# A change to a kernel

A Trainium2 kernel in raw Bass. Each change is traced through the code before it is run; then its result is given, and at the end why.

## The inputs

From the reference program:

~~~python
kernel_name = 'mk_xattn_ffn_d1_seqx_r8_72e220'
~~~

The reference program's inputs, by name, type and shape:

~~~text
x: float32 [64, 64, 128]
ctx_1024: float32 [64, 64, 128]
mask_BxS2_ff1: float32 [64, 64]
L0_xattn_wq: float32 [128, 128]
L0_xattn_wk: float32 [128, 128]
L0_xattn_wv: float32 [128, 128]
L0_xattn_ln_gamma: float32 [128]
L0_xattn_ln_beta: float32 [128]
L0_xattn_dense_w: float32 [128, 128]
L0_xattn_dense_b: float32 [128]
L0_ffn_ln1_g: float32 [128]
L0_ffn_ln1_b: float32 [128]
L0_ffn_ln2_g: float32 [128]
L0_ffn_ln2_b: float32 [128]
L0_ffn_Wq: float32 [128, 128]
L0_ffn_bq: float32 [128]
L0_ffn_Wk: float32 [128, 128]
L0_ffn_bk: float32 [128]
L0_ffn_Wv: float32 [128, 128]
L0_ffn_bv: float32 [128]
L0_ffn_Wp: float32 [128, 128]
L0_ffn_bp: float32 [128]
L0_ffn_gate_W: float32 [128, 8]
L0_ffn_gate_b: float32 [8]
L0_ffn_exp_W1: float32 [8, 128, 512]
L0_ffn_exp_b1: float32 [8, 512]
L0_ffn_exp_W2: float32 [8, 512, 128]
L0_ffn_exp_b2: float32 [8, 128]
~~~

## The kernel

This version passes the check below. Parts that the changes do not touch are left out, as marked.

~~~python
from contextlib import ExitStack
import concourse.bass as bass
from concourse import mybir
ALU = mybir.AluOpType
ACT = mybir.ActivationFunctionType
AX = mybir.AxisListType
F32 = mybir.dt.float32
F32R = mybir.dt.float32r
BF16 = mybir.dt.bfloat16
U32 = mybir.dt.uint32
I32 = mybir.dt.int32
P = 128
# ... lines 13 to 17 left out
def xattn_attention_moe(nc: bass.Bass, a, out):
    B, S, D = a["x"].shape
    HEADS = 16
    HD = D // HEADS
    TILES = B * S // P
    T = 4
    N = T * P
    GROUPS = TILES // T
    E, _, H = a["L0_ffn_exp_W1"].shape
    CH = H // P
# ... lines 28 to 31 left out
    TOKENS = B * S
    ROW = D + 2
    FIRST = 6
    BLOCKS = (2 * TOKENS + E * (P - 1)) // P
    SURE = -((E * (P - 1) - 2 * FIRST * N) // P)
    WHOLE = (2 * FIRST * N + E * (P - 1)) // P
    PART_BLOCKS = (SURE, BLOCKS - SURE)
    RESULTS_AT = WHOLE + 5
    LAST, PREV = GROUPS - 1, GROUPS - 2
# ... lines 41 to 51 left out
    with ExitStack() as ctx:
        def sb(name, shape, dt=F32):
            return ctx.enter_context(nc.sbuf_tensor(name, shape, dt))
        def lanes(name, shape, dt=F32):
            return [sb(f"{name}{u}", shape, dt) for u in LANES]
        def sems(names):
            return [ctx.enter_context(nc.semaphore(n)) for n in names.split()]
        bank = [ctx.enter_context(nc.psum_tensor(f"bank{k}", [P, 512], F32)) for k in range(8)]
        score_bank, probT_bank, pv_bank, front_bank, end_bank = bank[0:2], bank[2], bank[3], bank[4:7], bank[7]
        ident = sb("ident", [P, P])
# ... lines 62 to 73 left out
        before = sb("before", [P, P], BF16)
# ... lines 75 to 95 left out
        cols = sb("cols", [P, 8])
# ... lines 97 to 107 left out
        xa = place[5][:, 2, :, :]
# ... lines 109 to 134 left out
        x1 = lanes("x1", [P, T, D])
# ... lines 136 to 158 left out
        acc = sb("acc", [P, GROUPS, T, D])
# ... lines 160 to 180 left out
        jumped = sb("jumped", [1, max(PART_BLOCKS), 2 * E])
        second = sb("second", [1, BLOCKS])
        tail_of = sb("tail_of", [1, E], I32)
        block_e = sb("block_e", [1, BLOCKS])
        block_r = sb("block_r", [1, BLOCKS])
        expert_of = sb("expert_of", [1, BLOCKS], I32)
        row_of = sb("row_of", [1, BLOCKS], I32)
        w2 = sb("w2", [P, E, CH, D])
        b1 = sb("b1", [P, E, CH])
# ... lines 190 to 196 stand in the diff
        first = [places[:, i // 2, 2 * (i % 2) + j, :, :] for i in range(GROUPS) for j in range(2)]
        (w_loaded, wx_loaded, moe_loaded, stored, setup, ident_ok, consts, w_ready, zeroed, centred, blank_ok,
# ... lines 199 to 204 left out
         s_ps, mx_ok, sm_ps, p_ok, pT_ps, pT_ok, pv_ps, y_ok, yT_ps, yT_ok, f_ps, xa_ok, res_ok, a_var, a_rstd,
         aoff_ok, a_ok, copied_ok, aT2_ps, h2T_ok, lg_ps, lg_ok, topi_ok, dl_ok, e_ok, gate_step, picked_ok,
         rank_ps, rank_ok, slot_step, slot_ok, seen_ok, count_ps, tails_ok, blanked, table, table_ok,
         rT_ps, rT_ok, mid_ps, mid_ok, y2_ps, y2_ok, back_ok, out_ok, bias_ok) = sems(
# ... lines 209 to 215 left out
            "s_ps mx_ok sm_ps p_ok pT_ps pT_ok pv_ps y_ok yT_ps yT_ok f_ps xa_ok res_ok a_var a_rstd "
            "aoff_ok a_ok copied_ok aT2_ps h2T_ok lg_ps lg_ok topi_ok dl_ok e_ok gate_step picked_ok "
            "rank_ps rank_ok slot_step slot_ok seen_ok count_ps tails_ok blanked table table_ok "
            "rT_ps rT_ok mid_ps mid_ok y2_ps y2_ok back_ok out_ok bias_ok")
        au_ps, att_ok, aT_ps, aT_ok = (au0_ps, au1_ps), (att0_ok, att1_ok), (aT0_ps, aT1_ps), (aT0_ok, aT1_ok)
        c_loaded = sems("c_loaded0 c_loaded1")
        x_loaded = sems("x_loaded0 x_loaded1")
# ... lines 223 to 229 stand in the diff
            return v.rearrange("(p o) -> p o", o=1)
        def row(v):
# ... lines 232 to 240 left out
        G1, B1, G2, B2, BQ, BK, GX, BX = (slice(i, i + 1) for i in range(8))
# ... lines 242 to 263 left out
        result_dram = nc.dram_tensor("result_rows", (PAIRS, D), F32, kind="Internal").ap()
        result_v = result_dram.rearrange("(j g p t) d -> g j p t d", j=2, g=GROUPS, t=T)
# ... lines 266 to 274 left out
        with nc.Block() as block:
            @block.sync
            def _(sp):
                def load(u, group):
                    sp.dma_start(x_sb[u][:, :, :], x_v[group]).then_inc(x_loaded[u], 16)
                    sp.dma_start(c_sb[u][:, :, :], ctx_v[group]).then_inc(c_loaded[u], 16)
                    sp.dma_start(em[u][:, :], em_v[group], allow_slow_non_contiguous=True).then_inc(m_loaded[u], 16)
# ... lines 282 to 290 left out
                sp.dma_start(spare_v, blank[:, :].unsqueeze(1).broadcast_to([P, GROUPS, ROW])).then_inc(moe_loaded, 16)
# ... lines 292 to 304 left out
                def blank_tail(e):
                    sp.wait_ge(tails_ok, 1)
                    tail = sp.value_load(tail_of[0:1, e:e + 1], min_val=e * REGION, max_val=e * REGION + TOKENS)
                    sp.dma_start(sorted_dram[bass.ds(tail, P), :], blank[:, :]).then_inc(blanked, 16)
                def wait_part(p):
                    for u in LANES:
                        sp.wait_ge(scattered[u], (FIRST, GROUPS)[p] // 2 * 2 * T * 16)
# ... lines 312 to 314 left out
                def load_block(i, expert, place_of):
# ... lines 316 to 318 left out
                    sp.dma_start(rows[s][:, :], sorted_dram[bass.ds(place_of, P), :]).then_inc(row_loaded[s], 16)
                    if i >= 4:
                        sp.wait_ge(mid_ps, 2 * i - 6)
                    sp.dma_start(w1[s % 4][:, :], a["L0_ffn_exp_W1"][bass.ds(expert, 1)].rearrange("o p h -> (o p) h"))\
                      .then_inc(w1_loaded[s % 4], 16)
                def load_results(g):
                    for j in range(2):
                        sp.dma_start(first[2 * g + j], result_v[g][j]).then_inc(row_loaded[g], 16)
                for i in range(BLOCKS):
# ... lines 328 to 330 left out
                    if i == PART_BLOCKS[0]:
                        wait_part(1)
                    if chunk(i):
                        experts = table_part(mybir.EngineType.SP, expert_of, i, E - 1)
# ... lines 335 to 342 stand in the diff
                    load_results(g)
                sp.wait_ge(stored, 16 * GROUPS)
            @block.tensor
            def _(pe):
# ... lines 347 to 355 left out
                def context_T(k):
                    u = k % 2
                    pe.wait_ge(c_loaded[u], (k // 2 + 1) * 16)
                    if k >= 1:
                        pe.wait_ge(xT_ok, k)
                    if k >= AHEAD:
                        pe.wait_ge(rank_ok, k - AHEAD + 1)
# ... lines 363 to 491 left out
                def subtract_max(k, n):
                    pe.wait_ge(mx_ok, k * UNITS + n + 1)
                    pe.matmul(score_bank[n % 2][:, :], neg_ident[:, :],
                              mx[:, n % 2, :].unsqueeze(2).broadcast_to([P, HG, S]),
                              start=False, stop=True, skip_group_check=True).then_inc(sm_ps, 1)
# ... lines 497 to 503 left out
                def probs_values(k, n):
# ... lines 505 to 508 left out
                    if n % 2 == 0 and k * T + t >= 1:
                        pe.wait_ge(y_ok, k * T + t)
# ... lines 511 to 514 left out
                                         pT[:, j, :], vbd[u][:, t, :, hp, :], start=True, stop=True)
                    last.then_inc(pv_ps, 1)
# ... lines 517 to 523 stand in the diff
                    transposes(end_bank, y[k % 2]).then_inc(yT_ps, 1)
                def project_out(k):
                    pe.wait_ge(yT_ok, k + 1)
# ... lines 527 to 532 stand in the diff
                    lg = end_bank[:, 0:T * E].rearrange("p (t e) -> p t e", t=T)
                    pe.matmul(lg, ones_row[:, :], over_t(gb_row[:, :]), start=True, stop=True)
                    for t in range(T):
                        last = pe.matmul(lg[:, t, :], hgT[:, t, :], gate_w[:, :], start=False, stop=True,
                                         skip_group_check=True)
                    last.then_inc(lg_ps, 1)
                def ranks(k):
                    pe.wait_ge(picked_ok, k + 1)
                    pe.wait_ge(seen_ok, k + 1)
                    pe.wait_ge(lg_ok, k + 1)
                    rk = end_bank[:, 0:T * E].rearrange("p (t e) -> p t e", t=T)
                    pe.matmul(rk, before[:, :], picked[:, :, :], start=True, stop=True)
                    for n in range(1, T):
                        pe.matmul(rk[:, n:T, :], ones_bf[:, :], picked[:, 0:T - n, :], start=False, stop=True,
                                  skip_group_check=True)
                    pe.matmul(rk, ones_bf[:, :], over_t(seen_bf[:, :]), start=False, stop=True,
                              skip_group_check=True).then_inc(rank_ps, 1)
                def count_rows(p):
# ... lines 551 to 563 stand in the diff
                    pe.wait_ge(w1_loaded[s % 4], (i // 4 + 1) * 16)
                    if i >= 2:
# ... lines 566 to 572 stand in the diff
                    s = i % RING
                    if i >= 2:
                        pe.wait_ge(y2_ok, i - 1)
                    for c in range(CH):
                        pe.wait_ge(mid_ok, CH * i + c + 1)
                        last = pe.matmul(result[s % 2][:, 0:D], mid[s % 2][:, c, :],
                                         w2[:, bass.ds(expert, 1), c, :].rearrange("p o d -> p (o d)"),
                                         start=c == 0, stop=c == CH - 1)
                    last.then_inc(y2_ps, 1)
                def blocks(low, high):
                    for i in range(low, high):
                        if i == PART_BLOCKS[0]:
                            pe.wait_ge(table_ok, 2)
                        if chunk(i):
# ... lines 587 to 594 stand in the diff
                    if b - 4 in ALL:
                        probs_T(b - 4, 2)
                        probs_values(b - 4, 1)
                        scores(b - 4, 5)
                        probs_T(b - 4, 3)
                        probs_values(b - 4, 2)
                        subtract_max(b - 4, 4)
                    if b - 5 in ALL:
                        a_T(b - 5)
# ... lines 604 to 712 left out
                probs_values(PREV, 5)
                scores(LAST, 0)
                subtract_max(PREV, 7)
# ... lines 716 to 718 left out
                subtract_max(LAST, 0)
                probs_values(PREV, 6)
# ... lines 721 to 777 stand in the diff
                F0, F1, F2 = front_bank
# ... lines 779 to 797 left out
                def square_k(k):
# ... lines 799 to 801 left out
                    A(sq[:, 1, :], F1[:, :], ACT.Square).then_inc(sqk_ok, 1)
                def square_q(k):
# ... lines 804 to 806 left out
                    A(sq[:, 0, :], F2[:, :], ACT.Square).then_inc(sqq_ok, 1)
                def square_v(k):
# ... lines 809 to 811 left out
                    A(sq[:, 2, :], F0[:, :], ACT.Square).then_inc(sqv_ok, 1)
                def q_relu(k):
# ... lines 814 to 816 left out
                    A(qp[:, :], F2[:, :], ACT.Relu, bias=cols[:, BX], scale=cols[:, GX]).then_inc(qr_ok, 1)
# ... lines 818 to 823 left out
                def square_o(k):
# ... lines 825 to 827 left out
                    A(o_sq[:, :], F1[:, :], ACT.Square).then_inc(o2_ok, 1)
                def z_normal(k, tiles=range(T)):
                    u = k % 2
                    act.wait_ge(zoff_ok, k + 1)
                    if k >= 2:
                        act.wait_ge(xa_ok, k - 1)
                    for t in tiles:
                        last = A(zed[u][:, t, :], x1[u][:, t, :], ACT.Identity, bias=z_off[:, t:t + 1], scale=z_rs[:, t:t + 1])
                    if T - 1 in tiles:
                        last.then_inc(z_ok, 1)
                def copy_hT(k):
# ... lines 839 to 841 left out
                    A(h1T[:, :, :], t4(F0[:, :]), ACT.Identity, bias=cols[:, B1], scale=cols[:, G1]).then_inc(hT_ok, 1)
# ... lines 843 to 858 left out
                def exp_scores(k, n):
# ... lines 860 to 862 left out
                    A(pr[:, n % 2, :], score_bank[n % 2][:, :], ACT.Exp).then_inc(p_ok, 1)
# ... lines 864 to 871 left out
                def a_normal(k, tiles=range(T)):
                    u = k % 2
                    act.wait_ge(aoff_ok, k + 1)
                    if k >= 2:
                        act.wait_ge(scattered[u], k // 2 * 2 * T * 16)
                    for t in tiles:
                        last = A(send[u][:, t, 0, 0:D], xa[:, t, :], ACT.Identity, bias=e_off[:, t:t + 1], scale=e_rs[:, t:t + 1])
                    if T - 1 in tiles:
                        last.then_inc(a_ok, 1)
                def copy_h2T(k):
                    act.wait_ge(aT2_ps, k + 1)
                    A(hgT[:, :, :], t4(end_bank[:, :]), ACT.Identity, bias=cols[:, B2], scale=cols[:, G2])\
                        .then_inc(h2T_ok, 1)
                def second_copy(k):
                    act.wait_ge(a_ok, k + 1)
                    nc.scalar.copy(send[k % 2][:, :, 1, 0:D], send[k % 2][:, :, 0, 0:D]).then_inc(copied_ok, 1)
# ... lines 888 to 894 stand in the diff
                        act.wait_ge(y2_ps, i - 1)
                    for c in range(CH):
                        if c % 2 == 0:
                            act.wait_ge(mid_ps, 2 * i + c // 2 + 1)
                        A(mid[s][:, c, :], hidden[2 * s + c // 2][:, c % 2 * P:c % 2 * P + P], ACT.Gelu,
                          bias=b1[:, bass.ds(expert, 1), c]).then_inc(mid_ok, 1)
                def blocks(low, high):
                    for i in range(low, high):
                        if i == 0:
                            act.wait_ge(table_ok, 1)
                            act.wait_ge(moe_loaded, (2 * E + 2) * 16)
                        if i == PART_BLOCKS[0]:
                            act.wait_ge(table_ok, 2)
                        if chunk(i):
                            held["experts"], held["at"] = table_part(mybir.EngineType.Activation, expert_of, i, E - 1), i
                        gelu(i, held["experts"][i - held["at"]])
                held = {}
                def beat(b):
# ... lines 913 to 973 left out
                    if b - 1 in ALL:
# ... lines 975 to 981 stand in the diff
                for b in range(GROUPS + 2):
# ... lines 983 to 985 left out
                exp_scores(LAST, 0)
# ... lines 987 to 1027 stand in the diff
                for n in range(1, 2 * FIRST):
                    load_results(n // 2, n % 2)
                    if RESULTS_AT + n - 1 < BLOCKS:
                        blocks(RESULTS_AT + n - 1, RESULTS_AT + n)
# ... lines 1032 to 1034 left out
            def _(pool):
                G = nc.gpsimd
# ... lines 1037 to 1060 left out
                def head_masks():
# ... lines 1062 to 1068 left out
                    G.memset(ones_row[:, :], 1.0).then_inc(consts, 1)
# ... lines 1070 to 1092 left out
                def square_mask(k):
                    u = k % 2
                    pool.wait_ge(m_loaded[u], (k // 2 + 1) * 16)
                    if k >= 1:
                        pool.wait_ge(rsv_ok, k)
                    G.tensor_tensor(em2[:, :], em[u][:, :], em[u][:, :], ALU.mult).then_inc(em2_ok, 1)
# ... lines 1099 to 1103 left out
                def shift_x(k):
                    u = k % 2
                    pool.wait_ge(x_loaded[u], (k // 2 + 1) * 16)
# ... lines 1107 to 1110 left out
                    G.tensor_tensor(xpb[:, :, :], x_sb[u][:, :, :], over_t(beta_b[:, :]), ALU.add).then_inc(xpb_ok, 1)
# ... lines 1112 to 1120 left out
                def values(k):
                    pool.wait_ge(vn_ok, k + 1)
                    G.tensor_tensor(vp[:, :, :], vp[:, :, :], over_t(gamma_b[:, :]), ALU.mult).then_inc(value_step, 1)
                    pool.wait_ge(value_step, k + 1)
                    G.tensor_tensor(vp[:, :, :], vp[:, :, :], vb[:, :, :], ALU.add).then_inc(vp_ok, 1)
# ... lines 1126 to 1136 left out
                def z_bias(k):
                    pool.wait_ge(z_ok, k + 1)
                    G.tensor_tensor(zed[k % 2][:, :, :], zed[k % 2][:, :, :], over_t(bp_b[:, :]), ALU.add).then_inc(zb_ok, 1)
                def head_keys(k, n):
                    u, t = k % 2, n // 2
                    if n == 1:
                        pool.wait_ge(kf_ok, k + 1)
                    if k * UNITS + n >= 2:
                        pool.wait_ge(s_ps, k * UNITS + n - 1)
                    G.tensor_tensor(km[n % 2][:, :, :],
                                    kb[u][:, n % 2, t * S:t * S + S].unsqueeze(1).broadcast_to([P, HG, S]),
                                    head8[:, :].unsqueeze(2).broadcast_to([P, HG, S]), ALU.mult).then_inc(km_ok, 1)
# ... lines 1149 to 1157 stand in the diff
                        pool.wait_ge(slot_ok, k + 1)
                        pool.wait_ge(copied_ok, k + 1)
                    j, t = n // T, n % T
                    G.indirect_dma_start(
                        out=sorted_dram, out_offset=bass.IndirectOffsetOnAxis(ap=slot_u[u][:, j, t:t + 1], axis=0),
                        in_=send[u][:, t, j, :], in_offset=None).then_inc(scattered[u], 16)
                def scatter_two(k, half_tiles):
                    for n in range(2 * half_tiles, 2 * half_tiles + 2):
                        scatter(k, n)
                def blocks(low, high):
                    for i in range(low, high):
                        s = i % RING
                        pool.wait_ge(back_ok, i + 1)
                        G.indirect_dma_start(
                            out=result_dram, out_offset=bass.IndirectOffsetOnAxis(ap=rows[s][:, D:D + 1].bitcast(U32), axis=0),
                            in_=back[s % 4][:, :], in_offset=None, bounds_check=PAIRS - 1, oob_is_err=False).then_inc(returned[s], 16)
                def beat(b):
# ... lines 1175 to 1220 left out
                    if b - 4 in ALL:
                        scatter_two(b - 4, 3)
                for b in range(GROUPS + 1):
                    beat(b)
                head_keys(LAST, 1)
                z_bias(PREV)
# ... lines 1227 to 1269 stand in the diff
                F0, F1, F2 = front_bank
                def moments(src, st, out):
                    for t in range(T):
                        V.bn_stats(st[:, t, :], src[:, t, :])
                    dve.drain()
# ... lines 1275 to 1279 left out
                def x_moments(k):
                    u = k % 2
                    dve.wait_ge(x_loaded[u], (k // 2 + 1) * 16)
                    moments(x_sb[u], stats, mv)
                    dve.drain()
# ... lines 1285 to 1290 left out
                def centre_weights():
# ... lines 1292 to 1295 left out
                    V.tensor_scalar(neg_ident[:, :], ident[:, :], -1.0, None, ALU.mult).then_inc(centred, 1)
                    dve.wait_ge(centred, 1)
                    V.tensor_scalar(w_sum[:, :], w_sum[:, :], -1.0 / D, None, ALU.mult)
                    V.tensor_scalar(db_sum[:, :], db_sum[:, :], -1.0 / D, None, ALU.mult).then_inc(centred, 1)
# ... lines 1300 to 1313 left out
                def mask_columns(k):
# ... lines 1315 to 1319 left out
                    dve.wait_ge(m_loaded[u], (k // 2 + 1) * 16)
                    V.tensor_tensor(emb[:, :, :], em[u][:, :].unsqueeze(2).broadcast_to([P, T, BPT]),
                                    batch2[:, :].unsqueeze(1).broadcast_to([P, T, BPT]), ALU.mult).then_inc(emb_ok, 1)
                def sum_k(k):
                    dve.wait_ge(sqk_ok, k + 1)
                    V.tensor_reduce(ss[:, T:2 * T], t4(sq[:, 1, :]), AX.X, ALU.add)
                    dve.drain()
                    V.tensor_scalar(ve[:, T:2 * T], ss[:, T:2 * T], 1.0 / D, EPS_A, ALU.mult, ALU.add).then_inc(ssk_ok, 1)
                def sum_q(k):
                    dve.wait_ge(sqq_ok, k + 1)
                    V.tensor_reduce(ss[:, 0:T], t4(sq[:, 0, :]), AX.X, ALU.add)
                    dve.drain()
                    V.tensor_scalar(ve[:, 0:T], ss[:, 0:T], 1.0 / D, EPS_A, ALU.mult, ALU.add).then_inc(ssq_ok, 1)
                def sum_v(k):
                    dve.wait_ge(sqv_ok, k + 1)
                    V.tensor_reduce(ss[:, 2 * T:3 * T], t4(sq[:, 2, :]), AX.X, ALU.add)
                    dve.drain()
                    V.tensor_scalar(ve[:, 2 * T:3 * T], ss[:, 2 * T:3 * T], 1.0 / D, EPS_A, ALU.mult, ALU.add).then_inc(ssv_ok, 1)
                def key_scale(k):
                    if k == 0:
                        dve.wait_ge(w_loaded, 16 * len(other_weights))
                        V.tensor_scalar(bq_scaled[:, :], cols[:, BQ], SCALE, None, ALU.mult).then_inc(bias_ok, 1)
# ... lines 1342 to 1421 left out
                def residual_moments(k):
                    dve.wait_ge(x1_ok, k + 1)
                    moments(x1[k % 2], x1_stats, x1_mv)
                    dve.drain()
                    V.tensor_scalar(h_ve[:, :], x1_mv[:, :, 1], 1.0 + EPS_X, EPS_X * EPS_X, ALU.mult, ALU.add)
                    V.tensor_scalar(z_ve[:, :], x1_mv[:, :, 1], EPS_X, None, ALU.add).then_inc(z_var, 1)
                def h_normal(k):
# ... lines 1429 to 1431 left out
                    for t in range(T):
                        V.tensor_scalar(hn[:, t, :], x1[k % 2][:, t, :], x1_mv[:, t, 0:1], h_rs[:, t:t + 1],
                                        ALU.subtract, ALU.mult).then_inc(h_ok, 1)
# ... lines 1435 to 1439 left out
                def unit0_keys(k):
# ... lines 1441 to 1443 left out
                    V.tensor_tensor(km[0][:, :, :], kb[k % 2][:, 0, 0:S].unsqueeze(1).broadcast_to([P, HG, S]),
                                    head8[:, :].unsqueeze(2).broadcast_to([P, HG, S]), ALU.mult).then_inc(km0_ok, 1)
# ... lines 1446 to 1462 left out
                def attended(k, t):
# ... lines 1464 to 1469 left out
                    dve.drain()
# ... lines 1471 to 1475 left out
                    last.then_inc(y_ok, 1)
                def add_residual(k):
                    dve.wait_ge(f_ps, k + 1)
                    dve.wait_ge(zb_ok, k + 1)
                    if k >= 1:
                        dve.wait_ge(res_ok, k)
                        dve.wait_ge(a_ok, k)
                    V.tensor_tensor(xa[:, :, :], t4(end_bank[:, :]), zed[k % 2][:, :, :], ALU.add).then_inc(xa_ok, 1)
# ... lines 1484 to 1486 left out
                def a_stats(k):
                    dve.wait_ge(xa_ok, k + 1)
                    for t in range(T):
                        V.bn_stats(e_stats[:, t, :], xa[:, t, :])
                def a_variances(k):
                    dve.drain()
                    for t in range(T):
                        V.bn_aggr(e_mv[:, t, :], e_stats[:, t, :])
                    dve.drain()
                    V.tensor_scalar(e_ve[:, :], e_mv[:, :, 1], EPS_X, None, ALU.add).then_inc(a_var, 1)
                def a_offset(k):
                    dve.wait_ge(a_rstd, k + 1)
                    offset(e_off[:, :], e_mv[:, :, 0], e_rs[:, :]).then_inc(aoff_ok, 1)
                def copy_logits(k):
                    dve.wait_ge(lg_ps, k + 1)
# ... lines 1502 to 1512 stand in the diff
                def gates(k):
                    u = k % 2
# ... lines 1515 to 1524 left out
                def weights(k):
                    u = k % 2
                    dve.wait_ge(e_ok, k + 1)
                    for j in range(2):
                        V.tensor_scalar(send_w[u][:, :, j], dlt[:, :], (-0.5, 0.5)[j], 0.5, ALU.mult, ALU.add)
                def slots(k):
                    u = k % 2
                    dve.wait_ge(rank_ps, k + 1)
                    V.tensor_tensor(rank[:, :, :], end_bank[:, 0:T * E].rearrange("p (t e) -> p t e", t=T),
                                    over_t(region[:, :]), ALU.add).then_inc(rank_ok, 1)
                    V.tensor_reduce(added[:, :], picked[:, :, :].rearrange("p t e -> p e t"), AX.X, ALU.add).then_inc(slot_step, 1)
                    V.tensor_scalar(row0[:, :, :], row0[:, :, :], float(N), None, ALU.add)
                    dve.wait_ge(rank_ok, k + 1)
                    V.tensor_tensor(hot[:, :, :, :].rearrange("p j t e -> p j (t e)"),
                                    hot[:, :, :, :].rearrange("p j t e -> p j (t e)"),
                                    rank[:, :, :].rearrange("p t e -> p (t e)").unsqueeze(1).broadcast_to([P, 2, T * E]),
                                    ALU.mult).then_inc(slot_step, 1)
# ... lines 1542 to 1551 left out
                def tails():
                    dve.drain()
                    V.tensor_tensor(tail_of[:, :], counts[:, :], region[0:1, :], ALU.add).then_inc(tails_ok, 1)
                def blocks_in(dst, low, compare):
                    dve.drain()
                    V.tensor_tensor(full[:, :, :], counts[:, :].unsqueeze(2).broadcast_to([1, E, T * GROUPS]),
                                    steps128[:, low:low + T * GROUPS].unsqueeze(1).broadcast_to([1, E, T * GROUPS]), compare)
                    dve.drain()
# ... lines 1560 to 1564 left out
                def add_up(lengths, n):
                    V.tensor_tensor(part_sum[:, 0:n, 0:n], lengths.unsqueeze(1).broadcast_to([1, n, n]),
                                    upto[:, 0:n, 0:n], ALU.mult)
                    dve.drain()
                    V.tensor_reduce(last_block[:, 0:n], part_sum[:, 0:n, 0:n], AX.X, ALU.add)
                    dve.drain()
                def pass_ends(n, m):
                    V.tensor_tensor(past[:, 0:n, 0:m], block_i[:, 0:n].unsqueeze(2).broadcast_to([1, n, m]),
                                    last_block[:, 0:m].unsqueeze(1).broadcast_to([1, n, m]), ALU.is_ge)
                    dve.drain()
                def count_passed(n, m):
                    V.tensor_tensor(jumped[:, 0:n, 0:m], past[:, 0:n, 0:m], jump[:, 0:m].unsqueeze(1).broadcast_to([1, n, m]),
                                    ALU.mult)
                    V.tensor_reduce(block_e[:, 0:n], past[:, 0:n, 0:m], AX.X, ALU.add)
                    dve.drain()
                def add_jumps(n, m):
                    V.tensor_reduce(block_r[:, 0:n], jumped[:, 0:n, 0:m], AX.X, ALU.add)
                def whole_ends():
                    dve.drain()
                    V.tensor_scalar(jump[:, 0:E], whole[:, :], -float(P), float(REGION), ALU.mult, ALU.add)
                    add_up(whole[:, :], E)
                def first_table():
                    add_jumps(SURE, E)
                    V.tensor_scalar(expert_of[:, 0:SURE], block_e[:, 0:SURE], float(E - 1), None, ALU.min)
                    dve.drain()
                    V.scalar_tensor_tensor(out=row_of[:, 0:SURE], in0=block_i[:, 0:SURE], scalar=float(P),
                                           in1=block_r[:, 0:SURE], op0=ALU.mult, op1=ALU.add).then_inc(table_ok, 1)
                def segments():
                    dve.drain()
# ... lines 1594 to 1598 left out
                    dve.drain()
                    V.tensor_tensor(whole[:, :], taken[:, 1:E + 1], taken[:, 0:E], ALU.subtract)
                    dve.drain()
# ... lines 1602 to 1604 left out
                    dve.drain()
                    V.tensor_tensor(apart[:, :], start_row[:, 1:2 * E + 1], start_row[:, 0:2 * E], ALU.subtract)
                def second_lengths():
                    dve.drain()
                    V.tensor_tensor(length[:, E:2 * E], n_blocks[:, :], begun[:, :], ALU.subtract)
                    dve.drain()
# ... lines 1611 to 1613 left out
                def second_table():
                    n = BLOCKS - SURE
                    add_jumps(n, 2 * E)
                    dve.drain()
                    V.tensor_scalar(second[:, 0:n], block_e[:, 0:n], float(E), -float(E), ALU.is_ge, ALU.mult)
                    dve.drain()
                    V.scalar_tensor_tensor(out=expert_of[:, SURE:BLOCKS], in0=block_e[:, 0:n], scalar=float(2 * E - 1),
                                           in1=second[:, 0:n], op0=ALU.min, op1=ALU.add)
                    V.tensor_scalar(block_r[:, 0:n], block_r[:, 0:n], start_row[:, 0:1], None, ALU.add)
                    dve.drain()
                    V.scalar_tensor_tensor(out=row_of[:, SURE:BLOCKS], in0=block_i[:, 0:n], scalar=float(P),
                                           in1=block_r[:, 0:n], op0=ALU.mult, op1=ALU.add).then_inc(table_ok, 1)
# ... lines 1626 to 1635 stand in the diff
                    V.tensor_tensor(plain[s % 2][:, :], result[s % 2][:, 0:D],
                                    b2[:, bass.ds(expert, 1), :].rearrange("p o d -> p (o d)"), ALU.add).then_inc(y2_ok, 1)
                    dve.wait_ge(y2_ok, i + 1)
                    if i >= 4:
# ... lines 1640 to 1663 stand in the diff
                        self_values(b - 3)
# ... lines 1665 to 1755 left out
                score_max(LAST, 2)
# ... lines 1757 to 1785 stand in the diff
                a_stats(LAST)
                blocks(5, 6)
# ... lines 1788 to 1822 stand in the diff
        'L0_ffn_bp', 'L0_ffn_gate_W', 'L0_ffn_gate_b', 'L0_ffn_exp_W1', 'L0_ffn_exp_b1', 'L0_ffn_exp_W2',
# ... lines 1824 to 1839 left out
~~~

## The check

Each version is built for the chip and then run in the instruction-level simulator with its race detector on. The run must end, and the outputs must be finite and agree with the reference within bounds. A version can fail by a data race, a semaphore race, a deadlock, NaN or inf, wrong values, a read of memory that it has not written, or a refusal by the build. The simulator fills memory that was never written with NaN and refuses most reads of bytes that still belong to an earlier tile.

## Change 1, to the kernel above

~~~diff
--- before.py
+++ after.py
@@ -190,7 +190,7 @@
         b2 = sb("b2", [P, E, D])
         w1 = [sb(f"w1_{i}", [P, H]) for i in range(4)]
         rows = [sb(f"rows{i}", [P, ROW]) for i in range(RING)]
-        hT = lanes("hT", [P, P])
+        hT = [sb(f"hT{i}", [P, P]) for i in range(4)]
         mid = lanes("mid", [P, CH, P])
         plain = lanes("plain", [P, D])
         back = [sb(f"back{i}", [P, D]) for i in range(4)]
@@ -223,7 +223,7 @@
         m_loaded = sems("m_loaded0 m_loaded1")
         scattered = sems("scattered0 scattered1")
         w1_loaded = sems("w1_loaded0 w1_loaded1 w1_loaded2 w1_loaded3")
-        y_loaded = sems("y_loaded0 y_loaded1")
+        y_loaded = x_loaded + c_loaded + m_loaded
         row_loaded = sems(" ".join(f"row_loaded{i}" for i in range(RING)))
         returned = sems(" ".join(f"returned{i}" for i in range(RING)))
         def col(v):
@@ -335,8 +335,8 @@
                         places_of = table_part(mybir.EngineType.SP, row_of, i, SPARE + (GROUPS - 1) * P)
                         at = i
                     load_block(i, experts[i - at], places_of[i - at])
-                    if 0 <= i - (PART_BLOCKS[0] - E - 3) < E:
-                        blank_tail(i - (PART_BLOCKS[0] - E - 3))
+                    if 0 <= i - (PART_BLOCKS[0] - E - 1) < E:
+                        blank_tail(i - (PART_BLOCKS[0] - E - 1))
                 for s in range(RING):
                     sp.wait_ge(returned[s], ((BLOCKS - 1 - s) // RING + 1) * 16)
                 for g in range(FIRST, GROUPS):
@@ -517,7 +517,9 @@
                 def y_T(k):
                     pe.wait_ge(y_ok, (k + 1) * T)
                     pe.wait_ge(xT_ok, min(k + AHEAD, GROUPS))
-                    if k >= 1:
+                    if k == LAST:
+                        pe.wait_ge(xa_ok, k)
+                    elif k >= 1:
                         pe.wait_ge(rank_ok, k)
                     if k == FIRST:
                         pe.wait_ge(table, 1)
@@ -527,6 +529,10 @@
                     per_tile(end_bank, yT, wf[:, 3, :]).then_inc(f_ps, 1)
                 def a_T(k):
                     pe.wait_ge(a_ok, k + 1)
+                    if k == PREV:
+                        pe.wait_ge(xa_ok, GROUPS)
+                    elif k == LAST:
+                        pe.wait_ge(rank_ok, k)
                     transposes(end_bank, send[k % 2][:, :, 0, 0:D]).then_inc(aT2_ps, 1)
                 def gate_logits(k):
                     pe.wait_ge(h2T_ok, k + 1)
@@ -551,13 +557,13 @@
                     pe.wait_ge(seen_ok, (FIRST + 1, GROUPS + 1)[p])
                     pe.wait_ge(rank_ok, (FIRST, GROUPS)[p])
                     pe.matmul(end_bank[0:1, 0:E], ones_bf[:, 0:1], seen_bf[:, :], start=True, stop=True).then_inc(count_ps, 1)
-                turned, hidden, result = bank[0], (bank[2], bank[4], bank[5], bank[6]), (bank[1], bank[3])
+                turned, hidden, result = bank[0], (bank[5], bank[6], bank[2], bank[4]), (bank[1], bank[3])
                 def rows_T(i):
                     s = i % RING
                     pe.wait_ge(row_loaded[s], (i // RING + 1) * 16)
-                    if i >= 1:
-                        pe.wait_ge(rT_ok, i)
-                    pe.transpose(turned[:, 0:P], rows[s][:, 0:D], ident[:, :]).then_inc(rT_ps, 1)
+                    if i >= 2:
+                        pe.wait_ge(rT_ok, i - 1)
+                    pe.transpose(turned[:, i % 2 * P:i % 2 * P + P], rows[s][:, 0:D], ident[:, :]).then_inc(rT_ps, 1)
                 def middle(i):
                     s = i % RING
                     pe.wait_ge(rT_ok, i + 1)
@@ -566,7 +572,7 @@
                         pe.wait_ge(mid_ok, CH * (i - 1))
                     for c in range(CH):
                         last = pe.matmul(hidden[2 * (s % 2) + c // 2][:, c % 2 * P:c % 2 * P + P],
-                                         w1[s % 4][:, c * P:c * P + P], hT[s % 2][:, :], start=True, stop=True)
+                                         w1[s % 4][:, c * P:c * P + P], hT[s % 4][:, :], start=True, stop=True)
                         if c % 2:
                             last.then_inc(mid_ps, 1)
                 def output(i, expert):
@@ -587,8 +593,8 @@
                             held["experts"], held["at"] = table_part(mybir.EngineType.PE, expert_of, i, E - 1), i
                         if i + 1 < BLOCKS:
                             middle(i + 1)
-                        if i + 2 < BLOCKS:
-                            rows_T(i + 2)
+                        if i + 3 < BLOCKS:
+                            rows_T(i + 3)
                         output(i, held["experts"][i - held["at"]])
                 held = {}
                 def beat(b):
@@ -721,57 +727,62 @@
                 probs_T(PREV, 7)
                 probs_values(PREV, 7)
                 probs_T(LAST, 0)
+                subtract_max(LAST, 1)
                 scores(LAST, 2)
-                subtract_max(LAST, 1)
                 y_T(PREV)
                 probs_T(LAST, 1)
+                probs_values(LAST, 0)
+                subtract_max(LAST, 2)
                 scores(LAST, 3)
-                subtract_max(LAST, 2)
-                probs_values(LAST, 0)
                 project_out(PREV)
                 probs_T(LAST, 2)
+                probs_values(LAST, 1)
+                subtract_max(LAST, 3)
                 scores(LAST, 4)
-                subtract_max(LAST, 3)
-                probs_values(LAST, 1)
                 probs_T(LAST, 3)
+                probs_values(LAST, 2)
+                subtract_max(LAST, 4)
                 scores(LAST, 5)
-                subtract_max(LAST, 4)
-                probs_values(LAST, 2)
                 probs_T(LAST, 4)
+                probs_values(LAST, 3)
+                subtract_max(LAST, 5)
                 scores(LAST, 6)
-                subtract_max(LAST, 5)
-                probs_values(LAST, 3)
-                a_T(PREV)
                 probs_T(LAST, 5)
+                probs_values(LAST, 4)
+                subtract_max(LAST, 6)
                 scores(LAST, 7)
-                subtract_max(LAST, 6)
-                probs_values(LAST, 4)
-                gate_logits(PREV)
                 probs_T(LAST, 6)
+                probs_values(LAST, 5)
                 subtract_max(LAST, 7)
-                probs_values(LAST, 5)
                 pe.wait_ge(table_ok, 1)
                 pe.wait_ge(moe_loaded, (2 * E + 2) * 16)
+                rows_T(0)
+                rows_T(1)
                 probs_T(LAST, 7)
                 probs_values(LAST, 6)
-                rows_T(0)
-                ranks(PREV)
+                middle(0)
+                rows_T(2)
                 probs_values(LAST, 7)
-                middle(0)
-                rows_T(1)
                 blocks(0, 1)
+                pe.wait_ge(y_ok, GROUPS * T)
                 y_T(LAST)
                 blocks(1, 3)
                 project_out(LAST)
-                blocks(3, 11)
+                blocks(3, 6)
+                a_T(PREV)
+                blocks(6, 8)
+                gate_logits(PREV)
+                blocks(8, 12)
+                ranks(PREV)
+                blocks(12, 14)
                 a_T(LAST)
-                blocks(11, 13)
+                blocks(14, 16)
                 gate_logits(LAST)
-                blocks(13, 17)
+                blocks(16, 20)
                 ranks(LAST)
-                blocks(17, 20)
+                blocks(20, 23)
                 count_rows(1)
-                blocks(20, BLOCKS)
+                blocks(23, BLOCKS)
             @block.scalar
             def _(act):
                 A = nc.scalar.activation
@@ -888,7 +899,7 @@
                 def tanh_gap(k):
                     act.wait_ge(dl_ok, k + 1)
                     A(dlt[:, :], dlt[:, :], ACT.Tanh, scale=0.5).then_inc(e_ok, 1)
-                hidden = (bank[2], bank[4], bank[5], bank[6])
+                hidden = (bank[5], bank[6], bank[2], bank[4])
                 def gelu(i, expert):
                     s = i % 2
                     if i >= 2:
@@ -975,7 +986,7 @@
                         square_v(b - 1)
                         copy_xT(b - 1)
                 def load_results(g, j):
-                    act.dma_start(first[2 * g + j], result_v[g][j]).then_inc(y_loaded[g // 3], 16)
+                    act.dma_start(first[2 * g + j], result_v[g][j]).then_inc(y_loaded[g], 16)
                 def store(g):
                     act.wait_ge(out_ok, g + 1)
                     act.dma_start(out_v[g], acc[:, g, :, :]).then_inc(stored, 16)
@@ -987,41 +998,46 @@
                 copy_pT(PREV, 7)
                 copy_pT(LAST, 0)
                 exp_scores(LAST, 1)
-                z_normal(LAST, (0, 1))
                 copy_yT(PREV)
                 copy_pT(LAST, 1)
                 exp_scores(LAST, 2)
-                z_normal(LAST, (2, 3))
+                z_normal(LAST, (0, 1))
                 copy_pT(LAST, 2)
                 exp_scores(LAST, 3)
+                z_normal(LAST, (2, 3))
                 copy_pT(LAST, 3)
                 exp_scores(LAST, 4)
-                a_normal(PREV, (0, 1))
                 copy_pT(LAST, 4)
-                a_normal(PREV, (2, 3))
                 exp_scores(LAST, 5)
                 copy_pT(LAST, 5)
-                copy_h2T(PREV)
                 exp_scores(LAST, 6)
-                second_copy(PREV)
                 copy_pT(LAST, 6)
                 exp_scores(LAST, 7)
                 A(ahead[:, :], ahead[:, :], ACT.Gelu)
                 copy_pT(LAST, 7)
-                tanh_gap(PREV)
-                blocks(0, 2)
+                blocks(0, 1)
+                a_normal(PREV, (0, 1))
+                blocks(1, 2)
+                a_normal(PREV, (2, 3))
+                blocks(2, 3)
                 copy_yT(LAST)
-                blocks(2, 10)
+                blocks(3, 5)
+                second_copy(PREV)
+                blocks(5, 8)
+                copy_h2T(PREV)
+                blocks(8, 10)
                 a_normal(LAST, (0, 1))
                 blocks(10, 11)
                 a_normal(LAST, (2, 3))
-                blocks(11, 13)
+                blocks(11, 12)
+                tanh_gap(PREV)
+                blocks(12, 13)
+                second_copy(LAST)
+                blocks(13, 16)
                 copy_h2T(LAST)
-                blocks(13, 14)
-                second_copy(LAST)
-                blocks(14, 16)
+                blocks(16, 19)
                 tanh_gap(LAST)
-                blocks(16, RESULTS_AT)
+                blocks(19, RESULTS_AT)
                 for s in range(RING):
                     act.wait_ge(returned[s], ((WHOLE - s) // RING + 1) * 16)
                 load_results(0, 0)
@@ -1149,9 +1165,11 @@
                 def a_scale(k):
                     pool.wait_ge(a_var, k + 1)
                     inv_sqrt(e_rs[:, :], e_ve[:, :], T).then_inc(a_rstd, 1)
-                def keep_residual(k):
+                def keep_residual(k, tiles=slice(0, T)):
                     pool.wait_ge(xa_ok, k + 1)
-                    G.tensor_tensor(acc[:, k, :, :], x1[k % 2][:, :, :], xa[:, :, :], ALU.add).then_inc(res_ok, 1)
+                    last = G.tensor_tensor(acc[:, k, tiles, :], x1[k % 2][:, tiles, :], xa[:, tiles, :], ALU.add)
+                    if tiles.stop == T:
+                        last.then_inc(res_ok, 1)
                 def scatter(k, n):
                     u = k % 2
                     if n == 0:
@@ -1227,43 +1245,34 @@
                 head_keys(LAST, 2)
                 head_keys(LAST, 3)
                 scatter_two(PREV - 1, 0)
-                scatter(PREV - 1, 2)
+                scatter_two(PREV - 1, 1)
                 head_keys(LAST, 4)
-                scatter(PREV - 1, 3)
-                scatter(PREV - 1, 4)
+                scatter_two(PREV - 1, 2)
                 head_keys(LAST, 5)
-                scatter(PREV - 1, 5)
-                scatter(PREV - 1, 6)
+                scatter_two(PREV - 1, 3)
                 head_keys(LAST, 6)
+                z_bias(LAST)
+                head_keys(LAST, 7)
                 a_scale(PREV)
-                head_keys(LAST, 7)
+                pool.wait_ge(aoff_ok, PREV + 1)
                 keep_residual(PREV)
-                scatter(PREV - 1, 7)
-                z_bias(LAST)
-                scatter(PREV, 0)
-                blocks(0, 1)
-                scatter(PREV, 1)
-                blocks(1, 2)
-                scatter(PREV, 2)
-                blocks(2, 3)
-                scatter(PREV, 3)
-                blocks(3, 4)
-                scatter(PREV, 4)
-                blocks(4, 6)
+                blocks(0, 6)
                 a_scale(LAST)
-                blocks(6, 7)
-                scatter(PREV, 5)
-                blocks(7, 8)
-                scatter(PREV, 6)
-                blocks(8, 9)
-                scatter(PREV, 7)
-                blocks(9, 10)
-                keep_residual(LAST)
-                blocks(10, 19)
+                blocks(6, 10)
+                keep_residual(LAST, slice(0, 1))
+                blocks(10, 11)
+                keep_residual(LAST, slice(1, 2))
+                blocks(11, 12)
+                keep_residual(LAST, slice(2, 3))
+                blocks(12, 13)
+                keep_residual(LAST, slice(3, T))
+                for n in range(2 * T):
+                    scatter(PREV, n)
+                    blocks(13 + n, 14 + n)
                 for n in range(2 * T):
                     scatter(LAST, n)
-                    blocks(19 + n, 20 + n)
-                blocks(19 + 2 * T, BLOCKS)
+                    blocks(21 + n, 22 + n)
+                blocks(29, BLOCKS)
             @block.vector
             def _(dve):
                 V = nc.vector
@@ -1502,11 +1511,15 @@
                     V.tensor_copy(logits[:, :, :], end_bank[:, 0:T * E].rearrange("p (t e) -> p t e", t=T))\
                         .then_inc(lg_ok, 1)
                 def top_two(k):
+                    best(k)
+                    places_of_best(k)
+                def best(k):
                     dve.wait_ge(lg_ok, k + 1)
                     for t in range(T):
                         V.max(top[:, t, :], logits[:, t, :])
                     dve.drain()
                     V.tensor_tensor(dlt[:, :], top[:, :, 1], top[:, :, 0], ALU.subtract).then_inc(dl_ok, 1)
+                def places_of_best(k):
                     for t in range(T):
                         last = V.max_index(topi[:, t, :], top[:, t, :], logits[:, t, :])
                     last.then_inc(topi_ok, 1)
@@ -1626,10 +1639,10 @@
                 turned, result = bank[0], (bank[1], bank[3])
                 def turn(i):
                     dve.wait_ge(rT_ps, i + 1)
-                    if i >= 2:
-                        dve.wait_ge(mid_ps, 2 * i - 2)
-                    V.tensor_scalar(hT[i % 2][:, :], turned[:, 0:P], cols[:, G2], cols[:, B2], ALU.mult, ALU.add)\
-                        .then_inc(rT_ok, 1)
+                    if i >= 4:
+                        dve.wait_ge(mid_ps, 2 * i - 6)
+                    V.tensor_scalar(hT[i % 4][:, :], turned[:, i % 2 * P:i % 2 * P + P], cols[:, G2], cols[:, B2],
+                                    ALU.mult, ALU.add).then_inc(rT_ok, 1)
                 def weigh(i, expert):
                     s = i % RING
                     dve.wait_ge(y2_ps, i + 1)
@@ -1640,24 +1653,23 @@
                         dve.wait_ge(returned[(i - 4) % RING], ((i - 4) // RING + 1) * 16)
                     V.tensor_scalar(back[s % 4][:, :], plain[s % 2][:, :], rows[s][:, D + 1:D + 2], None, ALU.mult)\
                         .then_inc(back_ok, 1)
-                def add_results(g):
+                def add_result(g, j):
                     if g < FIRST:
-                        dve.wait_ge(y_loaded[g // 3], 32 * 3)
+                        dve.wait_ge(y_loaded[g], GROUPS // 2 * 16 + 32)
                     else:
                         dve.wait_ge(row_loaded[g], ((BLOCKS - 1 - g) // RING + 1) * 16 + 32)
                     dve.wait_ge(res_ok, g + 1)
-                    V.tensor_tensor(acc[:, g, :, :], acc[:, g, :, :], first[2 * g], ALU.add)
-                    dve.drain()
-                    V.tensor_tensor(acc[:, g, :, :], acc[:, g, :, :], first[2 * g + 1], ALU.add).then_inc(out_ok, 1)
+                    dve.drain()
+                    last = V.tensor_tensor(acc[:, g, :, :], acc[:, g, :, :], first[2 * g + j], ALU.add)
+                    if j == 1:
+                        last.then_inc(out_ok, 1)
                 def blocks(low, high):
                     for i in range(low, high):
                         if chunk(i):
                             held["experts"], held["at"] = table_part(mybir.EngineType.DVE, expert_of, i, E - 1), i
-                        if i + 2 < BLOCKS:
-                            turn(i + 2)
+                        if i + 3 < BLOCKS:
+                            turn(i + 3)
                         weigh(i, held["experts"][i - held["at"]])
-                        if i >= BLOCKS - 3:
-                            add_results(i - BLOCKS + 3)
                 held = {}
                 def beat(b):
                     if b - 3 in ALL:
@@ -1757,29 +1769,25 @@
                 whole_blocks()
                 score_max(LAST, 3)
                 whole_ends()
-                add_residual(PREV)
                 attended(LAST, 0)
                 score_max(LAST, 4)
-                a_stats(PREV)
-                a_variances(PREV)
+                pass_ends(SURE, E)
+                count_passed(SURE, E)
                 score_max(LAST, 5)
-                pass_ends(SURE, E)
-                a_offset(PREV)
+                first_table()
                 attended(LAST, 1)
                 score_max(LAST, 6)
-                count_passed(SURE, E)
-                first_table()
+                add_residual(PREV)
+                a_stats(PREV)
                 score_max(LAST, 7)
-                copy_logits(PREV)
-                top_two(PREV)
+                a_variances(PREV)
                 attended(LAST, 2)
-                gates(PREV)
                 dve.wait_ge(moe_loaded, (2 * E + 2) * 16)
                 turn(0)
-                weights(PREV)
-                slots(PREV)
+                turn(1)
+                a_offset(PREV)
+                turn(2)
                 attended(LAST, 3)
-                turn(1)
                 blocks(0, 4)
                 add_residual(LAST)
                 blocks(4, 5)
@@ -1788,35 +1796,51 @@
                 a_variances(LAST)
                 blocks(6, 8)
                 a_offset(LAST)
-                blocks(8, 10)
+                blocks(8, 9)
+                copy_logits(PREV)
+                best(PREV)
+                blocks(9, 10)
+                places_of_best(PREV)
+                blocks(10, 11)
+                gates(PREV)
+                blocks(11, 12)
+                weights(PREV)
+                blocks(12, 13)
+                slots(PREV)
+                blocks(13, 14)
                 begun_blocks(0)
-                blocks(10, 11)
+                blocks(14, 15)
                 segments()
-                blocks(11, 14)
+                blocks(15, 17)
                 copy_logits(LAST)
-                top_two(LAST)
-                blocks(14, 15)
+                best(LAST)
+                blocks(17, 18)
+                places_of_best(LAST)
+                blocks(18, 19)
                 gates(LAST)
-                blocks(15, 17)
+                blocks(19, 20)
                 weights(LAST)
-                blocks(17, 18)
+                blocks(20, 21)
                 slots(LAST)
-                blocks(18, 21)
+                blocks(21, 24)
                 take_counts(1)
                 tails()
-                blocks(21, 22)
+                blocks(24, 25)
                 begun_blocks(1)
-                blocks(22, 23)
+                blocks(25, 26)
                 second_lengths()
-                blocks(23, 24)
+                blocks(26, 27)
                 pass_ends(BLOCKS - SURE, 2 * E)
-                blocks(24, 25)
+                blocks(27, 28)
                 count_passed(BLOCKS - SURE, 2 * E)
-                blocks(25, 26)
+                blocks(28, 29)
                 second_table()
-                blocks(26, BLOCKS)
-                for g in range(3, GROUPS):
-                    add_results(g)
+                blocks(29, BLOCKS - 6)
+                for n in range(6):
+                    add_result(n // 2, n % 2)
+                    blocks(BLOCKS - 6 + n, BLOCKS - 5 + n)
+                for n in range(6, 2 * GROUPS):
+                    add_result(n // 2, n % 2)
 _INS = ['x', 'ctx_1024', 'mask_BxS2_ff1', 'L0_xattn_wq', 'L0_xattn_wk', 'L0_xattn_wv', 'L0_xattn_ln_gamma',
         'L0_xattn_ln_beta', 'L0_xattn_dense_w', 'L0_xattn_dense_b', 'L0_ffn_ln1_g', 'L0_ffn_ln1_b', 'L0_ffn_ln2_g',
         'L0_ffn_ln2_b', 'L0_ffn_Wq', 'L0_ffn_bq', 'L0_ffn_Wk', 'L0_ffn_bk', 'L0_ffn_Wv', 'L0_ffn_bv', 'L0_ffn_Wp',
~~~

### Trace

**Step 1. Hunks in order.**
- `hT` grows from 2 tiles to 4 (+1 KiB per partition).
- `y_loaded` becomes the six semaphores of `x_loaded + c_loaded + m_loaded`.
- `blank_tail` moves two blocks later on SP.
- `y_T(LAST)` waits `xa_ok`; `a_T` gains waits for PREV and LAST.
- `hidden` is permuted to banks 5, 6, 2, 4. `rows_T` writes alternate 128-column halves of `bank[0]` with the looser wait `rT_ok >= i - 1`. `middle` reads `hT[s % 4]`; `rows_T` runs three blocks ahead.
- The PE, ACT, Pool and DVE tails are reordered around `end_bank`, `xa`, `send`, `picked` and `dlt`.
- `load_results` increments `y_loaded[g]`; `keep_residual` takes tile slices; `top_two` is split.
- `turn` reads the alternating half and waits `mid_ps >= 2i - 6`; `add_result(g, j)` is interleaved with the last blocks.

**Step 2. Shared load semaphores.** `load(u, group)` adds 16 per group to lane u, so each lane's input total is `GROUPS // 2 * 16`. Two result loads add 32, and `add_result` waits for exactly that sum, for j = 0 too. Can a result increment meet an input wait? ACT issues result loads after `returned` covers block WHOLE. Since WHOLE is past SURE, those blocks need `wait_part(1)`, hence all groups scattered and every input load consumed. The list has six entries and FIRST is 6, so the indices fit.

**Step 3. hT ring.** `turn(4)` rewrites `hT[0]`, last read by `middle(0)`. Its wait is `mid_ps >= 2`, and `middle(0)` adds 2. `turn(7)` waits for 8, after `middle(3)`. The readers use `s % 4` with `s = i % RING`; RING's definition is omitted, but the passing code pairs `w1[s % 4]` with the SP wait `2 * i - 6`, which fits a multiple of four.

**Step 4. `end_bank` order.** PE order is project_out(PREV), y_T(LAST), project_out(LAST), a_T(PREV), gate_logits(PREV), ranks(PREV), a_T(LAST).
- y_T(LAST) waits `xa_ok >= LAST`, so the PREV residual has been read.
- a_T(PREV) waits `xa_ok >= GROUPS`, so the LAST residual has been read.
- ranks(PREV) waits `lg_ok`; a_T(LAST) waits `rank_ok >= LAST`; count_rows waits for its rank count.
Each write follows the previous reader.

**Step 5. Do the tails deadlock?** add_residual(LAST) follows DVE block 3 and needs project_out(LAST), after PE block 2. That needs ACT's copy_yT(LAST), after gelu 2, and y_T(LAST), after PE block 0. a_T(PREV), after PE block 5, then gets its `xa_ok`. copy_h2T(PREV) follows gelu 7, gate_logits(PREV) follows PE block 7, and copy_logits(PREV) follows DVE block 8. gates(PREV) follows block 10, ranks(PREV) sits before PE block 12, slots(PREV) follows DVE block 12, and Pool's scatter(PREV, 0) precedes its block 13. DVE block 12 needs only the return of block 8. No cycle appears. For LAST, ranks precedes PE block 20, gates follows DVE block 18, slots follows block 20, and Pool scatters before block 21.

**Step 6. `xa`, `e_rs`, `send`.** add_residual(LAST) overwrites `xa` only after `res_ok` and `a_ok` reach LAST. Those come from keep_residual(PREV) and a_normal(PREV), both ahead of it. a_scale(LAST) waits for `a_var`, downstream of that same `a_ok`, so `e_rs` is free. The four keep_residual slices increment at the last; each Pool core processes its share in order, so that completion covers the earlier slices.

**Step 7. Permuted banks.** middle(0) now writes banks 5 and 6 before probs_values(LAST, 7), while `probT_bank`, bank 2, is first rewritten by middle(1), after that unit's transposed probabilities were needed. result[1] is bank 3; y_T(LAST) precedes output(1) and waits for `y_ok` of the last tile. The front banks' final readers are partly in omitted lines.

**Step 8. `bank[0]`, first trips.** The writer is `pe.transpose(turned[:, i % 2 * P:i % 2 * P + P], ...)`, incrementing `rT_ps`. The reader is `turn(i)`: `dve.wait_ge(rT_ps, i + 1)`, then `V.tensor_scalar` over the same half, incrementing `rT_ok`. PE issues `rows_T(0)` and `rows_T(1)` back to back, and for i = 1 there is no `rT_ok` wait. turn(0) becomes eligible at `rT_ps = 1` and reads columns 0 to 127 of all 128 partitions. rows_T(1) writes columns 128 to 255 of the same 2 KiB bank and partitions. What orders them? rows_T(1) waits only for its row load, and turn(0) does not wait for `rT_ps = 2`. Nothing does.

**Step 9. Middle and last trips.** For i = 2 the wait is `rT_ok >= 1`: turn(0) is done, turn(1) may be reading. At PE block 10, `middle(11)` waits `rT_ok >= 12`, so turn(11) is done. rows_T(13) then waits `rT_ok >= 12`, already met. rows_T(12) incremented `rT_ps` to 13 in the previous block, so turn(12) is free to read half 0 while rows_T(13) writes half 1. The pair recurs up to rows_T(BLOCKS - 1) beside turn(BLOCKS - 2). Bytes are disjoint, so no value is overwritten. However, the Trainium skill's PSUM page says a TensorE write and a VectorE read on one bank and quadrant collide even at disjoint columns, and must be guarded by bank. The old wait `rT_ok >= i` supplied that guard; `i - 1` removes it.

**Step 10. Is there another guard?** PE's waits in `output` concern `y2_ok` and `mid_ok`, neither of which implies turn(i + 2): weigh(i - 2) precedes it on DVE. The rest of the pipeline keeps bank granularity: `mid_ps` is incremented only once both halves of a hidden bank are written. `bank[0]` is now the exception.

**Step 11. Result tail.** With GROUPS = 8, ACT issues both loads of group 0 before block RESULTS_AT and DVE needs them only before block BLOCKS - 6, after the WHOLE returns. The drain in `add_result` separates the two adds into `acc`. This closes.

**Step 12. Weighing.** Semaphore counts, rings and the reordered tails hold on the printed lines. The surviving fault is the unordered PE write beside a DVE read in `bank[0]`, present from rows_T(1) and turn(0) onward. The forecast is a PSUM bank conflict reported as a data race. The remaining doubt is whether the detector compares banks or only bytes; on bytes alone the version would pass.

Verdict before the run: it fails with a data race (chance of passing: 45 in 100).

### Result

The version failed with a data race.

~~~text
PsumBankConflict: PSUM bank conflict (core 0): DVE READ(bank0) and the earlier PE WRITE(bank0) both use PSUM bank 0, partitions 0-31, and nothing orders them: the earlier instruction is PE instruction #1976 and engine DVE is only synchronized with PE instructions through #1975.
Prior Instruction I-4200 :  PE Matmult wait:S[row_loaded1]>=16 out=[dt.float32@bank0_set+128:[[512, 128], [1, 128]]] in=[dt.float32@ident_set:[[128, 128], [1, 128]], dt.float32@rows1_set:[[130, 128], [1, 128]]] start_tensor_calc=True stop_tensor_calc=True is_transpose=True tile_size=(128, 128) tile_position=(0, 0)  update:S[rT_ps]++1
Current Instruction I-13403 : DVE TensorScalarPtr wait:S[rT_ps]>=1 out=[dt.float32@hT0_set:[[128, 128], [1, 128]]] in=[dt.float32@bank0_set:[[512, 128], [1, 128]], dt.float32@cols_set+2:[[8, 128], [1, 1]], dt.float32@cols_set+3:[[8, 128], [1, 1]]] op0=AluOpType.mult reverse0=False op1=AluOpType.add reverse1=False apply_transpose=False is_tensor_scalar_addr=False is_scalar_tensor_tensor=False is_tensor_tensor_scan=False negate_second_output=False  update:S[rT_ok]++1
~~~

## Trying a fix

Steps 8 and 9 found this fault. PE #1976 is `rows_T(1)`, writing `bank0_set+128` behind `row_loaded1` alone; the DVE instruction is `turn(0)`, released by `rT_ps` at 1. A repair must order every `turn(i - 1)` before `rows_T(i)`: disjoint halves do not, so `rT_ok >= i` returns.

~~~diff
--- before.py
+++ after.py
@@ -562,6 +562,6 @@
                     s = i % RING
                     pe.wait_ge(row_loaded[s], (i // RING + 1) * 16)
-                    if i >= 2:
-                        pe.wait_ge(rT_ok, i - 1)
+                    if i >= 1:
+                        pe.wait_ge(rT_ok, i)
                     pe.transpose(turned[:, i % 2 * P:i % 2 * P + P], rows[s][:, 0:D], ident[:, :]).then_inc(rT_ps, 1)
                 def middle(i):
~~~

Each transpose now follows the previous read of bank 0. The new risk is a cycle. `rows_T(1)` needs `turn(0)`, behind `attended(LAST, 2)`, whose `probs_values(LAST, 5)` PE has already issued. In block i, `rows_T(i + 3)` needs `turn(i + 2)` from DVE block i - 1, which needs only earlier output. The four `hT` tiles and the three-block lead stay. A hidden fault in left-out front-bank readers is the main remaining doubt. Chance of passing: 82 in 100.

The patched version passed the check.

The run confirms the cure: restoring `rT_ok >= i` orders the pair, and no second fault showed. The patched version was not run on a chip. It gives up the transpose's overlap with the previous turn, but keeps four `hT` tiles and the lead. "Which needs only earlier output" is false: `turn` also waits `mid_ps`, and `turn(2)` sits behind `a_offset(PREV)`, which needs Pool. What `attended` waits for was inferred, since those lines are left out. "A repair must order every `turn(i - 1)` before `rows_T(i)`" is too strict: the reverse order, with `turn(i - 1)` held until `rows_T(i)` is done, would satisfy the rule too.

## Why change 1 failed

The deciding rule is in the Trainium skill's PSUM page: two engines on one bank and quadrant must be ordered, whatever the columns. The passing kernel had `if i >= 1: pe.wait_ge(rT_ok, i)`, which put every transpose after the previous turn. A chip could meet this fault too: the page reports a collision error and wrong read data when such accesses overlap (not run).

The trace in hindsight. The forecast of a data race was right, though with 45 in 100 for a pass. Step 8 decided it. Step 5 is false in "DVE block 12 needs only the return of block 8": it also waits `y2_ps >= 13` for weigh(12), and `rT_ps >= 16` and `mid_ps >= 24` for turn(15). Still no cycle follows, since ranks(PREV), ahead of PE block 12, needs gates(PREV), after DVE block 10; the patched version ran to its end. Step 11's "With GROUPS = 8" follows from the printed shape of `x`, `P` and `T`. Step 3 leaned on the left-out RING, and step 7 left the front banks' last readers open; the passing run showed no fault at either. The first result settles step 12's doubt: the checker compares bank and partitions, not bytes alone. The recurrence in step 9 was not reached by the failing run.

To carry over. When two engines use different columns of one PSUM bank and a wait between them is loosened, check that their accesses to each shared quadrant are still ordered, because the unit to guard is bank and quadrant, not columns.
